# A change to a kernel

A Trainium2 kernel in raw Bass. Each change is traced through the code before it is run; then its result is given, and at the end why.

## The inputs

From the reference program:

~~~python
kernel_name = 'mk_vit_tower_cls_d1_tok_img512_r4_04ffef'
~~~

The reference program's inputs, by name, type and shape:

~~~text
x: float32 [64, 2, 104, 104]
cls_tok: float32 [1, 1, 128]
L0_tok_gamma: float32 [10, 104, 104]
L0_tok_beta: float32 [10, 104, 104]
L0_tok_W: float32 [128, 10, 8, 8]
L0_tok_b: float32 [128]
L0_attn_x_mark_enc: float32 [32, 128, 4]
L0_attn_x_dec: float32 [32, 64, 128]
L0_attn_x_mark_dec: float32 [32, 64, 4]
L0_attn_edge_index: int32 [2, 1024]
L0_attn_W1: float32 [1, 4]
L0_attn_b1: float32 [4]
L0_attn_W2: float32 [4, 4]
L0_attn_b2: float32 [4]
L0_attn_Wp: float32 [128, 640]
L0_attn_bp: float32 [128]
L0_ffn_ln_g: float32 [128]
L0_ffn_ln_b: float32 [128]
L0_ffn_Wq: float32 [128, 128]
L0_ffn_Wk: float32 [128, 128]
L0_ffn_Wv: float32 [128, 128]
L0_ffn_Wo: float32 [128, 128]
L0_ffn_qn_g: float32 [64]
L0_ffn_kn_g: float32 [64]
L0_ffn_gate_W: float32 [128, 8]
L0_ffn_gate_b: float32 [8]
L0_ffn_W1: float32 [8, 128, 512]
L0_ffn_b1: float32 [8, 512]
L0_ffn_W2: float32 [8, 512, 128]
L0_ffn_b2: float32 [8, 128]
~~~

## The kernel

This version passes the check below. Parts that the changes do not touch are left out, as marked.

~~~python
from contextlib import ExitStack
import concourse.bass as bass
from concourse import mybir
F32 = mybir.dt.float32
F16 = mybir.dt.float16
I32 = mybir.dt.int32
ALU = mybir.AluOpType
ACT = mybir.ActivationFunctionType
AX = mybir.AxisListType
B, C, S = 64, 2, 104
HP, PATCH = 4, 8
NP = S // PATCH
# ... lines 13 to 15 left out
D = 128
TOK = NP * NP + 1
NB = 4
G = B // NB
T = NB * TOK
TH = T // 2
QC = TOK // 2
TILES = T // QC
H, DH = 2, 64
E, FF = 8, 512
CH = FF // D
SLOTS = E * CH
LAG = 2
EPS_TOK, EPS_LN, EPS_L2 = 1e-7, 1e-5, 1e-12
EDGES = 1024
# ... lines 31 to 36 stand in the diff
CELLS = NG1 * NG1
R1, R0 = 4, 3
COL_B1, COL_TB, COL_BP, COL_LNG, COL_LNB, COL_CLS, COL_QN, COL_KN = 0, 32, 33, 34, 35, 36, 37, 38
PACK_A = {"gamma": SHIFTS * NP * NP, "conv_w": SHIFTS * D}
PACK_B = {"beta": SHIFTS * NP * NP, "cols": 39, "scal": 28, "wp": 5 * D, "wv_t": D, "wo": D, "wq": D,
          "wk": D, "gate_w": E, "gate_b": E, "b2": D}
def vit_tower(nc, cells1, cells0, pack_a, pack_b, edge, w1, w2, out):
    with ExitStack() as ctx:
        def sb(name, shape, dt=F32):
            return ctx.enter_context(nc.sbuf_tensor(name, shape, dt))
        def sem(name):
            return ctx.enter_context(nc.semaphore(name))
        bank = [ctx.enter_context(nc.psum_tensor(f"pair{i}", [128, 2, 512], F32)) for i in range(4)]
        hid_ps = bank[0:2]
        eo_ps = bank[2]
        fr_ps = bank[3]
        def flat(pair):
            return pair[:, :, :].rearrange("p b n -> p (b n)")
        def halves(ps):
            return ps[:, :, 0:TH]
        def two(ap):
            return ap.rearrange("p (b n) -> p b n", b=2)
# ... lines 59 to 71 left out
        gate_ws, gate_bs, b2_s = packs["gate_w"], packs["gate_b"][0:QC, :], packs["b2"][0:E, :]
        area = sb("area", [128, AREA])
        stage_all = sb("stage_sb", [128, NST * FF])
        stage = [stage_all[:, i * FF:(i + 1) * FF] for i in range(NST)]
        ident = sb("ident", [128, 128])
        ident16 = sb("ident16", [128, 128], F16)
        mean_m = sb("mean_m", [128, 128])
        count_m = sb("count_m", [128, 128])
        head_m = sb("head_m", [128, 128])
        mask = sb("mask", [QC, QC], mybir.dt.bfloat16)
        identb = sb("identb", [QC, QC], mybir.dt.bfloat16)
        conv_u = sb("conv_u", [128, NP * NP])
        conv_b = sb("conv_b", [128, NP * NP])
        adj_t = sb("adj_t", [128, 128])
# ... lines 86 to 92 stand in the diff
        edge_f = sb("edge_f", [128, 2 * EK])
        deg = sb("deg", [128, 4])
        stat = sb("stat", [128, 8 * B])
        img = sb("img", [128, 2 * B])
        rq = sb("rq", [QC, NB * 4])
        qn = sb("qn", [QC, NB * 4])
        mx = sb("mx", [QC, NB * 4])
        nbias = sb("nbias", [QC, NB * 4])
# ... lines 101 to 104 left out
        gts = sb("gts", [QC, TILES * E])
        gm = sb("gm", [QC, TILES * 2])
        gt_t = sb("gt_t", [E, T])
        gate_dram = nc.dram_tensor("gate_scratch", (E, T), F32, kind="Internal").ap()
        at = [0]
        def take(n, whole=area):
            at[0] += n
            return whole[:, at[0] - n:at[0]]
        N1, N0 = NG1 * B, NP * B
        row1 = [take(N1) for _ in range(R1)]
        row0 = [take(N0) for _ in range(R0)]
        sq1 = [take(N1) for _ in range(2)]
        sq0 = [take(N0) for _ in range(2)]
        ax1, as1, ax0, as0 = take(N1), take(N1), take(N0), take(N0)
        xg = [[take(N0) for _ in range(SHIFTS)] for _ in range(2)]
        assert at[0] <= AREA
        at[0] = 0
        oh = take(2 * EK * D // 2, stage_all).bitcast(F16)
# ... lines 123 to 138 stand in the diff
        yh, yl = take(T // 2).bitcast(F16), take(T // 2).bitcast(F16)
        assert at[0] <= AREA, at[0]
        consts_ready, pack_a_in, pack_b_in, edge_in = map(sem, ("consts_ready", "pack_a_in", "pack_b_in", "edge_in"))
        row1_in = [sem(f"row1_in{k}") for k in range(R1)]
        row0_in = [sem(f"row0_in{k}") for k in range(R0)]
        xsum_done, xsq_done, sqsum1_done, sqsum0_done = map(
            sem, ("xsum_done", "xsq_done", "sqsum1_done", "sqsum0_done"))
        fix_step, fixed = map(sem, ("fix_step", "fixed"))
        wstage_in, whi_done, wlo_done = map(sem, ("wstage_in", "whi_done", "wlo_done"))
        pe_prep, act_prep, dve_prep, pool_prep = map(sem, ("pe_prep", "act_prep", "dve_prep", "pool_prep"))
# ... lines 149 to 161 stand in the diff
        yh_ready, yl_ready = map(sem, ("yh_ready", "yl_ready"))
        logit_ps, lg_step, lge_ready, gate_step = map(sem, ("logit_ps", "lg_step", "lge_ready", "gate_step"))
        gt_ps, gt_ready, gate_out = map(sem, ("gt_ps", "gt_ready", "gate_out"))
        gate_in = [sem(f"gate_in{n}") for n in range(2)]
# ... lines 166 to 172 stand in the diff
            return two(ht[:, bass.ds(g * T, T)])
        SCORE = H * 3 * QC
        def score_at(h, c):
            return h * 3 * QC + c * QC, (c + 1) * QC
        def score_ps_at(b):
            return hid_ps[b // 2][0:QC, :, (b % 2) * 3 * QC:(b % 2 + 1) * 3 * QC]
# ... lines 179 to 184 left out
        def _(sp):
# ... lines 186 to 210 left out
            def gates(g, later=True):
                sp.wait_ge(gt_ready, g + 1)
                sp.dma_start(gate_dram, gt_t[:, :]).then_inc(gate_out, 16)
                sp.wait_ge(gate_out, 16 * (g + 1))
                if later:
                    sp.wait_ge(tmp_ready, g * E)
                for n in range(2):
                    e0, e1 = n * (E // 2), (n + 1) * (E // 2)
                    sp.dma_start(gbc[:, e0 * T:e1 * T], gate_dram[e0:e1, :].rearrange("e t -> (e t)")
                                 .partition_broadcast(128)).then_inc(gate_in[n], 16)
# ... lines 221 to 230 left out
        def _(pool):
# ... lines 232 to 299 left out
        def _(act):
            act.dma_start(edge_i[:, :], edge).then_inc(edge_in, 16)
            act.dma_start(packs["pack_b"][:, :], pack_b).then_inc(pack_b_in, 16)
            def prep_evac():
                act.wait_ge(pe_prep, 1)
                nc.scalar.activation(conv_u[:, :], hid_ps[0][:, 0, 0:NP * NP], ACT.Copy).then_inc(act_prep, 1)
                nc.scalar.activation(conv_b[:, :], hid_ps[0][:, 1, 0:NP * NP], ACT.Identity,
                                     bias=col(COL_TB)).then_inc(act_prep, 1)
                act.wait_ge(dve_prep, 1)
                nc.scalar.activation(deg[:, 1:2], deg[:, 0:1], ACT.Sqrt).then_inc(act_prep, 1)
                act.wait_ge(pe_prep, 4)
                nc.scalar.activation(adj, eo_ps[:, 0, 0:128], ACT.Copy).then_inc(act_prep, 1)
                act.wait_ge(pe_prep, 6)
                nc.scalar.activation(gcn_c[:, :], eo_ps[:, 0, 128:129], ACT.Identity,
                                     bias=col(COL_BP)).then_inc(act_prep, 1)
# ... lines 315 to 321 stand in the diff
                    act.wait_ge(sqsum1_done, a - 1)
                nc.scalar.activation(sq1[a % 2], row1[a % R1], ACT.Square).then_inc(xsq_done, 1)
            def squares0(p):
                act.wait_ge(row0_in[p % R0], 16 * (p // R0 + 1))
                if p >= 2:
                    act.wait_ge(sqsum0_done, p - 1)
                nc.scalar.activation(sq0[p % 2], row0[p % R0], ACT.Square).then_inc(xsq_done, 1)
# ... lines 329 to 341 left out
            tokens_out(NP - 1)
            act.wait_ge(pack_b_in, 16)
            nc.scalar.activation(ht[:, :].rearrange("p (b t) -> p t b", t=TOK)[:, 0, :],
                                 col(COL_CLS).broadcast_to([128, B]), ACT.Copy).then_inc(tok_done, 1)
            act.wait_ge(stat_step, 14)
            nc.scalar.activation(stat[:, 5 * B:6 * B], stat[:, 4 * B:5 * B], ACT.Sqrt, bias=eps[:, 0:1]).then_inc(act_stat, 1)
            for i in range(2 * E):
                act.wait_ge(wstage_in, 16 * (i + 1))
# ... lines 350 to 393 stand in the diff
                    for h in range(H):
                        n = 4 * b + 2 * c + h
                        o0, w = score_at(h, c)
                        nc.scalar.activation(probs[:, b * SCORE + o0:b * SCORE + o0 + w],
# ... lines 398 to 414 stand in the diff
                n = g * SLOTS + slot
                act.wait_ge(hid_ps_ready, n + 1)
                if slot >= 2:
                    act.wait_ge(hlo_ready, n - 1)
                nc.scalar.activation(two(hid[slot % 2]), halves(hid_ps[slot % 2]), ACT.Gelu_apprx_tanh,
                                     bias=col(COL_B1 + slot)).then_inc(hid_ready, 1)
                if slot % 2:
                    if slot >= 3:
# ... lines 423 to 436 stand in the diff
        def _(pe):
            mm, tr = nc.tensor.matmul, nc.tensor.transpose
            pe.wait_ge(consts_ready, 1)
            pe.wait_ge(pack_a_in, 16)
            pe.wait_ge(pack_b_in, 16)
            def prepare():
                for n, src in enumerate((gam, beta)):
                    for s in range(SHIFTS):
                        last = mm(hid_ps[0][:, n, 0:NP * NP], conv_w[:, s * D:(s + 1) * D],
# ... lines 446 to 461 left out
                for h in range(H):
                    last = mm(eo_ps[:, 1, 0:D] if h == 0 else hid_ps[0][:, 0, 0:D], wv_t[h * DH:(h + 1) * DH, :],
# ... lines 464 to 468 left out
                for h in range(H):
                    last = mm(eo_ps[:, 0, 2 * D + 2:2 * D + 3], wvo[:, h * D:(h + 1) * D], col(COL_LNB),
                              start=(h == 0), stop=(h == H - 1))
                last.then_inc(pe_prep, 1)
            def conv(p):
# ... lines 474 to 476 left out
                for s in range(SHIFTS):
                    for a, b in ((0, 512), (512, N0)):
                        last = mm(flat(fr_ps)[:, a:b], conv_w[:, s * D:(s + 1) * D], xg[p % 2][s][:, a:b],
# ... lines 480 to 486 left out
            mm(hid_ps[0][:, 0, 0:2 * B], count_m[:, :], stat[:, 0:2 * B], start=True, stop=True).then_inc(pe_stat, 1)
            pe.wait_ge(tok_done, NP + 1)
            pe.wait_ge(wlo_done, 2 * E)
            def both(lhs, rhs, start=True, stop=True):
# ... lines 491 to 550 stand in the diff
                    for c in range(2):
                        w = (c + 1) * QC
                        mm(ps[:, h, c * QC:c * QC + w], qs[p, (2 * b + c) * QC:(2 * b + c + 1) * QC],
                           kb[p, b * TOK:b * TOK + w], start=True, stop=False)
                        last = mm(ps[:, h, c * QC + w - QC:c * QC + w], identb[:, :], mask[:, :], start=False, stop=True)
                last.then_inc(score_ps, 1)
            def turn_probs(g, b, later):
                pe.wait_ge(p_ready, g * NB + b + 1)
                if b >= 2:
                    pe.wait_ge(pt_ready, g * NB + b - 1)
                elif later:
                    pe.wait_ge(tmp_ready, g * E)
                for n in range(3 * H):
                    last = tr(eo_ps[0:QC, b % 2, n * QC:(n + 1) * QC],
                              probs[:, b * SCORE + n * QC:b * SCORE + (n + 1) * QC], ident[0:QC, 0:QC])
# ... lines 566 to 612 stand in the diff
                    pe.wait_ge(yl_ready, g + 1)
                elif slot >= 2 and slot % 2 == 0:
                    pe.wait_ge(hid_ready, n - 1)
                elif slot >= 2:
                    pe.wait_ge(hhi_act, g * (SLOTS // 2) + (slot - 1) // 2)
                w = slice(slot * D, (slot + 1) * D)
                for i, (lhs, rhs) in enumerate(((w1h, yh), (w1h, yl), (w1l, yh))):
                    for j in range(2):
                        last = mm(hid_ps[slot % 2][:, j, 0:TH], lhs[:, w], rhs[:, j * TH:(j + 1) * TH],
                                  start=(i == 0), stop=(i == 2))
                last.then_inc(hid_ps_ready, 1)
            def experts_out(g, m):
                n = g * SLOTS + m
                pe.wait_ge(hlo_ready, n + 1)
                if m and m % CH == 0:
                    pe.wait_ge(tmp_ready, g * E + m // CH)
                w = slice(m * D, (m + 1) * D)
                for i, (lhs, rhs) in enumerate(((w2h, hh[m % 3]), (w2h, hl[m % 3]), (w2l, hh[m % 3]))):
                    for j in range(2):
# ... lines 632 to 651 stand in the diff
        def _(dve):
            v = nc.vector
            def prepare():
                dve.wait_ge(pe_prep, 2)
                v.tensor_reduce(deg[:, 0:1], hid_ps[1][:, 0, 0:D], AX.X, ALU.add).then_inc(dve_prep, 1)
                dve.wait_ge(act_prep, 3)
                v.reciprocal(deg[:, 2:3], deg[:, 1:2]).then_inc(dve_prep, 1)
                dve.wait_ge(dve_prep, 2)
# ... lines 660 to 685 left out
            for p in range(NP):
# ... lines 687 to 693 left out
                for s, (src, c0) in enumerate(((row0[p % R0], 0), (lower, 0), (lower, 1), (upper, 0), (upper, 1))):
                    gv = gam_v[:, s, p, :].unsqueeze(2).broadcast_to([128, NP, B])
                    last = v.tensor_tensor(xg[p % 2][s].rearrange("p (j b) -> p j b", b=B),
# ... lines 697 to 727 left out
            v.reciprocal(img[:, 0:B], stat[:, 5 * B:6 * B]).then_inc(stat_step, 1)
            dve.wait_ge(stat_step, 15)
            v.scalar_tensor_tensor(img[:, B:2 * B], stat[:, 2 * B:3 * B], -1.0, img[:, 0:B],
                                   ALU.mult, ALU.mult).then_inc(stat_step, 1)
            dve.wait_ge(stat_step, 16)
# ... lines 733 to 740 stand in the diff
                                               ALU.mult, ALU.add).then_inc(fix_step, 1)
                    for b in range(NB):
                        dve.wait_ge(fix_step, NB * g + (b + 1))
                        h_b = ht[:, bass.ds(g * T + (b * TOK + 1), NP * NP)]
# ... lines 745 to 778 stand in the diff
                ps = hid_ps[m][0:QC, :, 0:2 * 3 * QC].rearrange("p h (i n) -> p i h n", i=2)
                for c in range(2):
                    v.tensor_reduce(mx4[:, c], ps[:, :, :, c * QC:(2 * c + 1) * QC],
                                    AX.X, ALU.max).then_inc(max_ready, 1)
                dve.wait_ge(max_ready, 2 * (g * (NB // 2) + m + 1))
                v.scalar_tensor_tensor(nbias[:, 8 * m:8 * m + 8], mx[:, 8 * m:8 * m + 8], -1.0,
                                       rq[:, 8 * m:8 * m + 8], ALU.mult, ALU.mult).then_inc(nb_ready, 1)
            def normalise(g, b):
# ... lines 787 to 789 left out
                for c in range(2):
                    for h in range(H):
                        o0, w = score_at(h, c)
                        p = probs[:, b * SCORE + o0:b * SCORE + o0 + w]
                        n = 4 * b + 2 * c + h
                        last = v.tensor_scalar(p, p, rs[:, n:n + 1], None, ALU.mult)
                last.then_inc(p_ready, 1)
            def turned(g, b):
                dve.wait_ge(pt_ps, g * NB + b + 1)
# ... lines 799 to 815 stand in the diff
                v.tensor_tensor(yl, y32, yh, ALU.subtract).then_inc(yl_ready, 1)
                dve.wait_ge(logit_ps, g + 1)
                lg3 = lg[:, :].rearrange("p (t e) -> p t e", e=E)
                v.tensor_tensor(lg3, eo_ps[0:QC, 0, 0:TILES * E].rearrange("p (t e) -> p t e", e=E),
                                gate_bs.unsqueeze(1).broadcast_to([QC, TILES, E]), ALU.add).then_inc(lg_step, 1)
                dve.wait_ge(lg_step, 3 * g + 1)
                v.tensor_reduce(gm[:, 0:TILES], lg3, AX.X, ALU.max).then_inc(lg_step, 1)
# ... lines 823 to 828 stand in the diff
                dve.wait_ge(gate_step, 3 * g + 1)
                v.reciprocal(gm[:, 0:TILES], gm[:, TILES:2 * TILES]).then_inc(gate_step, 1)
                dve.wait_ge(gate_step, 3 * g + 2)
# ... lines 832 to 845 stand in the diff
                if slot >= 3:
                    dve.wait_ge(chunk_used, n - 2)
                if slot % 2:
                    dve.wait_ge(hhi_act, g * (SLOTS // 2) + (slot + 1) // 2)
                else:
                    v.tensor_copy(hh[slot % 3], hid[slot % 2]).then_inc(hhi_dve, 1)
                    dve.wait_ge(hhi_dve, g * (SLOTS // 2) + slot // 2 + 1)
                v.tensor_tensor(hl[slot % 3], hid[slot % 2], hh[slot % 3], ALU.subtract).then_inc(hlo_ready, 1)
            def weigh(g, e):
                dve.wait_ge(chunk_used, g * SLOTS + (e + 1) * CH)
                dve.wait_ge(gate_in[e // (E // 2)], 16 * (g + 1))
                if e >= 2:
                    dve.wait_ge(acc_step, g * E + e - 1)
                v.tensor_tensor(two(tmp[e % 2]), halves(eo_ps), two(gbc[:, e * T:(e + 1) * T]),
                                ALU.mult).then_inc(tmp_ready, 1)
            def expert_slot(g, slot):
                if slot < SLOTS:
# ... lines 863 to 879 stand in the diff
    from concourse.bass_utils import run_bass_kernel_spmd
    def a(name):
        return np.asarray(inputs[name])
    def pack(layout, parts):
        for name, n in layout.items():
            assert parts[name].shape == (128, n), name
# ... lines 886 to 917 left out
~~~

## The check

Each version is built for the chip and then run in the instruction-level simulator with its race detector on. The run must end, and the outputs must be finite and agree with the reference within bounds. A version can fail by a data race, a semaphore race, a deadlock, NaN or inf, wrong values, a read of memory that it has not written, or a refusal by the build. The simulator fills memory that was never written with NaN and refuses most reads of bytes that still belong to an earlier tile.

## Change 1, to the kernel above

~~~diff
--- before.py
+++ after.py
@@ -31,6 +31,9 @@
 EK = EDGES // 128
 NST = 4
 AREA = 22444
+QK_SLOTS = {7: "q", 10: "k", 29: "sums"}
+EARLY_SLOTS = {4: "fix", 13: "mean", 14: "dev", 15: "sq"}
+GATE_SLOTS = {2: "turn", 4: "bias"}
 MASKED = -1e30
 COUNT = C * SHIFTS * S * S
 KP = C * PATCH * PATCH
@@ -86,7 +89,7 @@
         gcn_m = sb("gcn_m", [128, 4 * D])
         gcn_c = sb("gcn_c", [128, 1])
         wvo = sb("wvo", [128, H * D])
-        att_b = sb("att_b", [128, 3])
+        att_b = sb("att_b", [128, 4])
         gq = sb("gq", [128, 2])
         eps = sb("eps", [128, 4])
         edge_i = sb("edge_i", [128, 2 * EK], I32)
@@ -123,16 +126,16 @@
         iota_f, adj_n, adj = (take(D, stage_all) for _ in range(3))
         assert at[0] <= NST * FF
         at[0] = 0
-        dev, sq, std = take(T), take(T), take(T)
-        probs = area[0:QC, 0:NB * 6 * QC]
-        h1 = take(4 * T)
-        vp = h1[0:QC, 0:NB * 512]
-        rst, xh, qs, kb, sqq = (take(T) for _ in range(5))
-        fix = sqq[:, 0:NB * NP * NP]
+        dev, sq, h1 = take(T), take(T), take(4 * T)
+        sqk, fix = h1[:, 0:T], h1[:, T:T + NB * NP * NP]
+        rst, krst, xh, qs, kb, sqq = (take(T) for _ in range(6))
         hid = [take(T) for _ in range(2)]
         hh = [take(T // 2).bitcast(F16) for _ in range(3)]
         hl = [take(T // 2).bitcast(F16) for _ in range(3)]
         gbc = take(E * T)
+        vp = gbc[0:QC, 0:NB * 512]
+        probs = gbc[0:QC, NB * 512:NB * (512 + 6 * QC)]
+        assert NB * (512 + 6 * QC) <= (E - 1) * T
         tmp = [take(T) for _ in range(2)]
         pt = [take(6 * QC) for _ in range(2)]
         y32, acc = take(T), take(T)
@@ -149,13 +152,13 @@
         stat_step, act_stat, pe_stat, mul_done = map(sem, ("stat_step", "act_stat", "pe_stat", "mul_done"))
         conv_done, tok_done = map(sem, ("conv_done", "tok_done"))
         mean_ps, dev_ready, sq_ready, var_ps = map(sem, ("mean_ps", "dev_ready", "sq_ready", "var_ps"))
-        std_ready, rst_ready, xh_ready = map(sem, ("std_ready", "rst_ready", "xh_ready"))
+        ln1_ready, rst_ready, xh_ready = map(sem, ("ln1_ready", "rst_ready", "xh_ready"))
         g_ps, h1_ready, gcn_ps, h2_ready = map(sem, ("g_ps", "h1_ready", "gcn_ps", "h2_ready"))
         mean2_ps, dev2_ready, sq2_ready, var2_ps = map(sem, ("mean2_ps", "dev2_ready", "sq2_ready", "var2_ps"))
-        std2_ready, rst2_ready, hx_ready = map(sem, ("std2_ready", "rst2_ready", "hx_ready"))
+        ln2_ready, rst2_ready, hx_ready = map(sem, ("ln2_ready", "rst2_ready", "hx_ready"))
         q_ps, q_ready, k_ps, k_ready = map(sem, ("q_ps", "q_ready", "k_ps", "k_ready"))
-        ss_ready, ss_ps, ssd_ready = map(sem, ("ss_ready", "ss_ps", "ssd_ready"))
-        krst_ready, qk_ready = map(sem, ("krst_ready", "qk_ready"))
+        ss_ready, ss_ps, ssln_ready = map(sem, ("ss_ready", "ss_ps", "ssln_ready"))
+        krst_ready, kn_ready = map(sem, ("krst_ready", "kn_ready"))
         vp_ps, vp_ready, score_ps, max_ready = map(sem, ("vp_ps", "vp_ready", "score_ps", "max_ready"))
         nb_ready, exp_ready, rs_ready, p_ready = map(sem, ("nb_ready", "exp_ready", "rs_ready", "p_ready"))
         pt_ps, pt_ready, pv_ps, y_ready = map(sem, ("pt_ps", "pt_ready", "pv_ps", "y_ready"))
@@ -166,7 +169,7 @@
         hid_ps_ready, hid_ready, hhi_act, hhi_dve = map(sem, ("hid_ps_ready", "hid_ready", "hhi_act", "hhi_dve"))
         hlo_ready, chunk_used, tmp_ready, acc_step = map(sem, ("hlo_ready", "chunk_used", "tmp_ready", "acc_step"))
         b2_ps, acc_init, out_done = map(sem, ("b2_ps", "acc_init", "out_done"))
-        PREP_PE, PREP_ACT, PREP_POOL, PREP_DVE = 8, 8, 15 + 1 + 2 * EK, 22
+        PREP_PE, PREP_ACT, PREP_POOL, PREP_DVE = 8, 9, 15 + 1 + 2 * EK, 22
         def col(n):
             return cols[:, n:n + 1]
         def tokens(g):
@@ -315,7 +318,10 @@
                 nc.scalar.activation(wvo[:, 0:D], eo_ps[:, 1, 0:D], ACT.Copy).then_inc(act_prep, 1)
                 nc.scalar.activation(wvo[:, D:2 * D], hid_ps[0][:, 0, 0:D], ACT.Copy).then_inc(act_prep, 1)
                 act.wait_ge(pe_prep, 8)
-                nc.scalar.activation(att_b[:, :], eo_ps[:, 0, 256:259], ACT.Copy).then_inc(act_prep, 1)
+                nc.scalar.activation(att_b[:, 0:3], eo_ps[:, 0, 256:259], ACT.Copy).then_inc(act_prep, 1)
+                act.wait_ge(dve_prep, PREP_DVE)
+                nc.scalar.activation(att_b[:, 3:4], eo_ps[:, 0, 256:257], ACT.Identity,
+                                     scale=gq[:, 1:2]).then_inc(act_prep, 1)
             def squares1(a):
                 act.wait_ge(row1_in[a % R1], 16 * (a // R1 + 1))
                 if a >= 2:
@@ -350,44 +356,54 @@
                 hi = w1h if i < E else w2h
                 j = i % E
                 nc.scalar.activation(hi[:, j * FF:(j + 1) * FF], stage[i % NST], ACT.Copy).then_inc(whi_done, 1)
-            def front(g, slot):
-                if slot == 2:
+            def early(g, step):
+                if step == "sq":
                     act.wait_ge(dev_ready, g + 1)
                     nc.scalar.activation(sq, dev, ACT.Square).then_inc(sq_ready, 1)
-                if slot == 4:
+            def graph(g, step):
+                if step == "ln1":
                     act.wait_ge(var_ps, g + 1)
-                    nc.scalar.activation(two(std), halves(fr_ps), ACT.Sqrt, bias=eps[:, 1:2]).then_inc(std_ready, 1)
-                if slot in (7, 8):
+                    nc.scalar.activation(two(rst), halves(fr_ps), ACT.Ln, bias=eps[:, 1:2]).then_inc(ln1_ready, 1)
+                    act.wait_ge(ln1_ready, g + 1)
+                    nc.scalar.activation(rst, rst, ACT.Exp, scale=-0.5).then_inc(rst_ready, 1)
+                if step == "relu":
                     act.wait_ge(g_ps, g + 1)
-                    for c in (0, 1) if slot == 7 else (2, 3):
+                    for c in range(4):
                         nc.scalar.activation(two(h1[:, c * T:(c + 1) * T]), halves(fr_ps), ACT.Relu,
                                              bias=scal[:, 4 + c:5 + c], scale=scal[:, c:c + 1]).then_inc(h1_ready, 1)
-                if slot == 16:
+                if step == "sq2":
                     act.wait_ge(dev2_ready, g + 1)
                     nc.scalar.activation(sq, dev, ACT.Square).then_inc(sq2_ready, 1)
-                if slot == 18:
+                if step == "ln2":
                     act.wait_ge(var2_ps, g + 1)
-                    nc.scalar.activation(two(std), halves(fr_ps), ACT.Sqrt, bias=eps[:, 2:3],
-                                         scale=1.0 + EPS_LN).then_inc(std2_ready, 1)
-                if slot == 21:
+                    nc.scalar.activation(two(rst), halves(fr_ps), ACT.Ln, bias=eps[:, 2:3],
+                                         scale=1.0 + EPS_LN).then_inc(ln2_ready, 1)
+                    act.wait_ge(ln2_ready, g + 1)
+                    nc.scalar.activation(rst, rst, ACT.Exp, scale=-0.5).then_inc(rst2_ready, 1)
+            def queries_keys(g, step):
+                if step == "q":
                     act.wait_ge(q_ps, g + 1)
-                    nc.scalar.activation(two(qs), halves(fr_ps), ACT.Identity, bias=att_b[:, 0:1]).then_inc(q_ready, 1)
-                if slot == 23:
+                    nc.scalar.activation(two(sqq), halves(fr_ps), ACT.Square, bias=att_b[:, 0:1]).then_inc(ss_ready, 1)
+                    nc.scalar.activation(two(qs), halves(fr_ps), ACT.Identity, bias=att_b[:, 3:4],
+                                         scale=gq[:, 1:2]).then_inc(q_ready, 1)
+                if step == "k":
                     act.wait_ge(k_ps, g + 1)
+                    nc.scalar.activation(two(sqk), halves(fr_ps), ACT.Square, bias=att_b[:, 1:2]).then_inc(ss_ready, 1)
                     nc.scalar.activation(two(kb), halves(fr_ps), ACT.Identity, bias=att_b[:, 1:2]).then_inc(k_ready, 1)
-                if slot == 24:
-                    act.wait_ge(q_ready, g + 1)
-                    nc.scalar.activation(sqq, qs, ACT.Square).then_inc(ss_ready, 1)
-                    act.wait_ge(k_ready, g + 1)
-                    nc.scalar.activation(sq, kb, ACT.Square).then_inc(ss_ready, 1)
-                if slot == 26:
+                if step == "norms":
                     act.wait_ge(ss_ps, g + 1)
-                    nc.scalar.activation(two(std), halves(fr_ps), ACT.Sqrt, bias=eps[:, 3:4]).then_inc(ssd_ready, 1)
-                    nc.scalar.activation(qn[:, :], fr_ps[0:QC, 0, TH:TH + NB * 4], ACT.Sqrt,
-                                         bias=eps[0:QC, 3:4]).then_inc(ssd_ready, 1)
-            def values_evac(g, b):
+                    nc.scalar.activation(two(krst), halves(fr_ps), ACT.Ln, bias=eps[:, 3:4]).then_inc(ssln_ready, 1)
+                    nc.scalar.activation(qn[:, :], fr_ps[0:QC, 0, TH:TH + NB * 4], ACT.Ln,
+                                         bias=eps[0:QC, 3:4]).then_inc(ssln_ready, 1)
+                    act.wait_ge(ssln_ready, 2 * (g + 1))
+                    nc.scalar.activation(krst, krst, ACT.Exp, scale=-0.5).then_inc(krst_ready, 1)
+                    nc.scalar.activation(rq[:, :], qn[:, :], ACT.Exp, scale=-0.5).then_inc(krst_ready, 1)
+            def values_evac(g, b, later):
                 act.wait_ge(vp_ps, g * NB + b + 1)
-                nc.scalar.activation(vp[:, b * 512:(b + 1) * 512], fr_ps[0:QC, b % 2, :], ACT.Copy).then_inc(vp_ready, 1)
+                if b == 0 and later:
+                    act.wait_ge(tmp_ready, g * E - 1)
+                nc.scalar.activation(vp[:, b * 512:(b + 1) * 512], hid_ps[b // 2][0:QC, b % 2, :],
+                                     ACT.Copy).then_inc(vp_ready, 1)
             def exps(g, b):
                 act.wait_ge(nb_ready, g * (NB // 2) + b // 2 + 1)
                 for c in range(2):
@@ -398,17 +414,26 @@
                                              score_ps_at(b)[:, h, c * QC:c * QC + w], ACT.Exp,
                                              bias=nbias[:, n:n + 1], scale=rq[:, n:n + 1],
                                              accum_out=sm[:, n:n + 1]).then_inc(exp_ready, 1)
-            def attention(g):
-                values_evac(g, 0)
-                values_evac(g, 1)
+            def attention(g, later, ahead):
+                queries_keys(g, "norms")
+                values_evac(g, 0, later)
+                values_evac(g, 1, later)
+                if ahead:
+                    graph(g + 1, "ln1")
+                values_evac(g, 2, later)
+                values_evac(g, 3, later)
                 exps(g, 0)
                 exps(g, 1)
-                values_evac(g, 2)
-                values_evac(g, 3)
+                if ahead:
+                    graph(g + 1, "relu")
                 exps(g, 2)
                 exps(g, 3)
+                if ahead:
+                    graph(g + 1, "sq2")
                 act.wait_ge(pv_ps, NB * (g + 1))
-                nc.scalar.activation(two(y32), halves(fr_ps), ACT.Identity, bias=att_b[:, 2:3]).then_inc(y_ready, 1)
+                nc.scalar.activation(two(y32), halves(hid_ps[0]), ACT.Identity, bias=att_b[:, 2:3]).then_inc(y_ready, 1)
+                if ahead:
+                    graph(g + 1, "ln2")
                 act.wait_ge(lg_step, 3 * (g + 1))
                 nc.scalar.activation(lge[:, :], lg[:, :], ACT.Exp).then_inc(lge_ready, 1)
             def experts(g, slot):
@@ -423,14 +448,25 @@
                         act.wait_ge(chunk_used, n - 2)
                     nc.scalar.activation(two(hh[slot % 3]), halves(hid_ps[slot % 2]), ACT.Gelu_apprx_tanh,
                                          bias=col(COL_B1 + slot)).then_inc(hhi_act, 1)
-            for slot in range(SLOTS):
-                front(0, slot)
-            attention(0)
-            with act.Fori(1, G) as g:
+            def ffn(g, ahead):
                 for slot in range(SLOTS):
-                    experts(g - 1, slot)
-                    front(g, slot)
-                attention(g)
+                    experts(g, slot)
+                    if slot in QK_SLOTS:
+                        queries_keys(g + 1, QK_SLOTS[slot])
+                    if ahead and slot in EARLY_SLOTS:
+                        early(g + 2, EARLY_SLOTS[slot])
+            early(0, "sq")
+            for step in ("ln1", "relu", "sq2", "ln2"):
+                graph(0, step)
+            queries_keys(0, "q")
+            queries_keys(0, "k")
+            early(1, "sq")
+            attention(0, False, True)
+            with act.Fori(1, G - 1) as g:
+                ffn(g - 1, True)
+                attention(g, True, True)
+            ffn(G - 2, False)
+            attention(G - 1, True, False)
             for slot in range(SLOTS):
                 experts(G - 1, slot)
         @block.tensor
@@ -491,60 +527,66 @@
                 for j in range(2):
                     last = mm(fr_ps[:, j, 0:TH], lhs, rhs[:, j, :], start=start, stop=stop)
                 return last
-            def front(g, slot, first=False):
-                if slot == 1:
+            def early(g, step, later=True):
+                if step == "mean":
                     pe.wait_ge(fixed, g + 1)
-                    if not first:
-                        pe.wait_ge(acc_init, g)
+                    if later:
+                        pe.wait_ge(k_ready, g)
                     both(mean_m[:, :], tokens(g)).then_inc(mean_ps, 1)
-                if slot == 3:
+            def graph(g, step):
+                if step == "var":
                     pe.wait_ge(sq_ready, g + 1)
                     both(mean_m[:, :], two(sq)).then_inc(var_ps, 1)
-                if slot == 6:
+                if step == "edges":
                     pe.wait_ge(xh_ready, g + 1)
                     both(adj_t[:, :], two(xh)).then_inc(g_ps, 1)
-                if slot == 9:
+                if step == "plain":
                     pe.wait_ge(h1_ready, 4 * (g + 1))
                     both(wp_t[:, 0:D], two(xh), stop=False)
-                if 10 <= slot < 14:
-                    c = slot - 10
-                    last = both(gcn_m[:, c * D:(c + 1) * D], two(h1[:, c * T:(c + 1) * T]),
-                                start=False, stop=(c == 3))
-                    if c == 3:
+                if step in range(4):
+                    last = both(gcn_m[:, step * D:(step + 1) * D], two(h1[:, step * T:(step + 1) * T]),
+                                start=False, stop=(step == 3))
+                    if step == 3:
                         last.then_inc(gcn_ps, 1)
-                if slot == 15:
+                if step == "mean2":
                     pe.wait_ge(h2_ready, g + 1)
                     both(mean_m[:, :], tokens(g)).then_inc(mean2_ps, 1)
-                if slot == 17:
+                if step == "var2":
                     pe.wait_ge(sq2_ready, g + 1)
                     both(mean_m[:, :], two(sq)).then_inc(var2_ps, 1)
-                if slot == 20:
+            def queries_keys(g, step, later=True, ahead=True):
+                if step == "q":
                     pe.wait_ge(hx_ready, g + 1)
+                    if later:
+                        pe.wait_ge(acc_init, g)
                     both(wq_s, two(xh)).then_inc(q_ps, 1)
-                if slot == 22:
+                if step == "k":
                     pe.wait_ge(q_ready, g + 1)
                     both(wk_s, two(xh)).then_inc(k_ps, 1)
-                if slot == 25:
+                if step == "sums":
                     pe.wait_ge(k_ready, g + 1)
                     pe.wait_ge(ss_ready, 2 * (g + 1))
-                    both(head_m[:, :], two(sq))
+                    if ahead:
+                        pe.wait_ge(dev_ready, g + 2)
+                    both(head_m[:, :], two(sqk))
                     for t in range(TILES):
                         last = mm(fr_ps[0:QC, 0, TH + 2 * t:TH + 2 * t + 2], sqq[:, t * QC:(t + 1) * QC],
                                   head_m[:, 0:DH + 1:DH], start=True, stop=True)
                     last.then_inc(ss_ps, 1)
-            def values(g, b):
-                if b < 2:
-                    pe.wait_ge(ssd_ready, 2 * (g + 1))
-                else:
-                    pe.wait_ge(vp_ready, g * NB + b - 1)
+            def values(g, b, later):
+                if b == 0 and later:
+                    pe.wait_ge(hid_ready, g * SLOTS - 1)
+                if b == 2 and later:
+                    pe.wait_ge(hhi_act, g * (SLOTS // 2))
                 for k in range(2):
                     t = 2 * b + k
-                    last = mm(fr_ps[0:QC, b % 2, k * H * D:(k + 1) * H * D], xh[:, t * QC:(t + 1) * QC], wvo[:, :],
-                              start=True, stop=True)
+                    last = mm(hid_ps[b // 2][0:QC, b % 2, k * H * D:(k + 1) * H * D], xh[:, t * QC:(t + 1) * QC],
+                              wvo[:, :], start=True, stop=True)
                 last.then_inc(vp_ps, 1)
             def scores(g, b):
                 if b == 0:
-                    pe.wait_ge(qk_ready, 2 * (g + 1))
+                    pe.wait_ge(kn_ready, g + 1)
+                pe.wait_ge(vp_ready, g * NB + 2 * (b // 2) + 2)
                 ps = score_ps_at(b)
                 for h in range(H):
                     p = slice(h * DH, (h + 1) * DH)
@@ -566,47 +608,64 @@
                 last.then_inc(pt_ps, 1)
             def weigh(g, b):
                 pe.wait_ge(pt_ready, g * NB + b + 1)
-                if b == 0:
-                    pe.wait_ge(vp_ready, NB * (g + 1))
                 for k in range(2):
                     for h in range(H):
                         v0 = b * 512 + k * H * D + h * D
                         p0 = h * 3 * QC + k * TOK
                         y0 = (b % 2) * TOK
-                        last = mm(fr_ps[:, b // 2, y0 + k * QC:y0 + TOK], vp[:, v0:v0 + D],
+                        last = mm(hid_ps[0][:, b // 2, y0 + k * QC:y0 + TOK], vp[:, v0:v0 + D],
                                   pt[b % 2][0:QC, p0:p0 + TOK - k * QC],
                                   start=(k == 0 and h == 0), stop=(k == 1 and h == H - 1))
                 last.then_inc(pv_ps, 1)
-            def attention(g, later):
-                values(g, 0)
-                values(g, 1)
+            def gates(g, step):
+                if step == "turn":
+                    pe.wait_ge(gate_step, 3 * (g + 1))
+                    for t in range(TILES):
+                        b, m = t // NB, t % NB
+                        last = tr(fr_ps[0:E, b, m * QC:(m + 1) * QC], gts[:, t * E:(t + 1) * E], ident[0:QC, 0:QC])
+                    last.then_inc(gt_ps, 1)
+                if step == "bias":
+                    pe.wait_ge(gt_ready, g + 1)
+                    both(b2_s, two(gt_t[:, :])).then_inc(b2_ps, 1)
+            def attention(g, later, ahead):
+                if not later:
+                    values(g, 0, later)
+                    values(g, 1, later)
+                values(g, 2, later)
+                values(g, 3, later)
+                if ahead:
+                    pe.wait_ge(ssln_ready, 2 * (g + 1))
+                    graph(g + 1, "var")
                 scores(g, 0)
                 scores(g, 1)
                 scores(g, 2)
                 scores(g, 3)
-                values(g, 2)
-                values(g, 3)
+                if ahead:
+                    graph(g + 1, "edges")
                 turn_probs(g, 0, later)
                 turn_probs(g, 1, later)
+                if ahead:
+                    graph(g + 1, "plain")
                 weigh(g, 0)
+                weigh(g, 1)
+                if ahead:
+                    graph(g + 1, 0)
+                    graph(g + 1, 1)
                 turn_probs(g, 2, later)
-                weigh(g, 1)
                 turn_probs(g, 3, later)
+                if ahead:
+                    graph(g + 1, 2)
+                    graph(g + 1, 3)
                 weigh(g, 2)
                 weigh(g, 3)
+                if ahead:
+                    graph(g + 1, "mean2")
                 pe.wait_ge(y_ready, g + 1)
                 pe.wait_ge(pt_ready, NB * (g + 1))
                 for t in range(TILES):
                     last = mm(eo_ps[0:QC, 0, t * E:(t + 1) * E], y32[:, t * QC:(t + 1) * QC], gate_ws,
                               start=True, stop=True)
                 last.then_inc(logit_ps, 1)
-                pe.wait_ge(gate_step, 3 * (g + 1))
-                for t in range(TILES):
-                    b, m = t // NB, t % NB
-                    last = tr(eo_ps[0:E, b, D + m * QC:D + (m + 1) * QC], gts[:, t * E:(t + 1) * E], ident[0:QC, 0:QC])
-                last.then_inc(gt_ps, 1)
-                pe.wait_ge(gt_ready, g + 1)
-                both(b2_s, two(gt_t[:, :])).then_inc(b2_ps, 1)
             def experts_in(g, slot):
                 n = g * SLOTS + slot
                 if slot == 0:
@@ -632,20 +691,40 @@
                         last = mm(eo_ps[:, j, 0:TH], lhs[:, w], rhs[:, j * TH:(j + 1) * TH],
                                   start=(m % CH == 0 and i == 0), stop=(m % CH == CH - 1 and i == 2))
                 last.then_inc(chunk_used, 1)
-            for slot in range(SLOTS):
-                front(0, slot, first=True)
-            attention(0, False)
-            with pe.Fori(1, G) as g:
+            def ffn(g, ahead):
                 for slot in range(SLOTS + LAG):
                     if slot < SLOTS:
-                        experts_in(g - 1, slot)
-                        front(g, slot)
+                        experts_in(g, slot)
+                        if slot == 0:
+                            graph(g + 1, "var2")
+                        if slot in GATE_SLOTS:
+                            gates(g, GATE_SLOTS[slot])
+                        if slot in QK_SLOTS:
+                            queries_keys(g + 1, QK_SLOTS[slot], ahead=ahead)
+                        if ahead and slot in EARLY_SLOTS:
+                            early(g + 2, EARLY_SLOTS[slot])
+                    else:
+                        values(g + 1, slot - SLOTS, True)
                     if slot >= LAG:
-                        experts_out(g - 1, slot - LAG)
-                attention(g, True)
+                        experts_out(g, slot - LAG)
+            early(0, "mean", later=False)
+            for step in ("var", "edges", "plain", 0, 1, 2, 3, "mean2", "var2"):
+                graph(0, step)
+            queries_keys(0, "q", later=False)
+            queries_keys(0, "k")
+            early(1, "mean")
+            queries_keys(0, "sums")
+            attention(0, False, True)
+            with pe.Fori(1, G - 1) as g:
+                ffn(g - 1, True)
+                attention(g, True, True)
+            ffn(G - 2, False)
+            attention(G - 1, True, False)
             for slot in range(SLOTS + LAG):
                 if slot < SLOTS:
                     experts_in(G - 1, slot)
+                    if slot in GATE_SLOTS:
+                        gates(G - 1, GATE_SLOTS[slot])
                 if slot >= LAG:
                     experts_out(G - 1, slot - LAG)
         @block.vector
@@ -733,8 +812,8 @@
             dve.wait_ge(act_prep, PREP_ACT)
             dve.wait_ge(tok_done, NP + 1)
             dve.wait_ge(conv_done, NP)
-            def front(g, slot):
-                if slot == 0:
+            def early(g, step):
+                if step == "fix":
                     for b in range(NB):
                         v.scalar_tensor_tensor(fix[:, b * NP * NP:(b + 1) * NP * NP], conv_u[:, :],
                                                img[:, bass.ds(g * NB + (B + b), 1)], conv_b[:, :],
@@ -745,34 +824,27 @@
                         last = v.scalar_tensor_tensor(h_b, h_b, img[:, bass.ds(g * NB + b, 1)],
                                                       fix[:, b * NP * NP:(b + 1) * NP * NP], ALU.mult, ALU.add)
                     last.then_inc(fixed, 1)
-                if slot == 1:
+                if step == "dev":
                     dve.wait_ge(mean_ps, g + 1)
                     v.tensor_tensor(two(dev), tokens(g), halves(fr_ps), ALU.subtract).then_inc(dev_ready, 1)
-                if slot == 5:
-                    dve.wait_ge(std_ready, g + 1)
-                    v.reciprocal(rst, std).then_inc(rst_ready, 1)
+            def graph(g, step):
+                if step == "xh":
                     dve.wait_ge(rst_ready, g + 1)
                     v.tensor_tensor(xh, dev, rst, ALU.mult).then_inc(xh_ready, 1)
-                if slot == 14:
+                if step == "h2":
                     dve.wait_ge(gcn_ps, g + 1)
                     v.scalar_tensor_tensor(tokens(g), halves(fr_ps), gcn_c[:, 0:1], tokens(g),
                                            ALU.add, ALU.add).then_inc(h2_ready, 1)
-                if slot == 15:
+                if step == "dev2":
                     dve.wait_ge(mean2_ps, g + 1)
                     dve.wait_ge(h2_ready, g + 1)
                     v.tensor_tensor(two(dev), tokens(g), halves(fr_ps), ALU.subtract).then_inc(dev2_ready, 1)
-                if slot == 19:
-                    dve.wait_ge(std2_ready, g + 1)
-                    v.reciprocal(rst, std).then_inc(rst2_ready, 1)
+                if step == "hx":
                     dve.wait_ge(rst2_ready, g + 1)
                     v.scalar_tensor_tensor(xh, dev, col(COL_LNG), rst, ALU.mult, ALU.mult).then_inc(hx_ready, 1)
-                if slot == 27:
-                    dve.wait_ge(ssd_ready, 2 * (g + 1))
-                    v.reciprocal(rst, std).then_inc(krst_ready, 1)
-                    v.reciprocal(rq[:, :], qn[:, :]).then_inc(krst_ready, 1)
-                    dve.wait_ge(krst_ready, 2 * (g + 1))
-                    v.tensor_tensor(kb, kb, rst, ALU.mult).then_inc(qk_ready, 1)
-                    v.tensor_scalar(qs, qs, gq[:, 1:2], None, ALU.mult).then_inc(qk_ready, 1)
+            def keys_norm(g):
+                dve.wait_ge(krst_ready, 2 * (g + 1))
+                v.tensor_tensor(kb, kb, krst, ALU.mult).then_inc(kn_ready, 1)
             def maxima(g, m):
                 dve.wait_ge(score_ps, (g * (NB // 2) + m + 1) * 2)
                 mx4 = mx[:, 8 * m:8 * m + 8].rearrange("p (i c h) -> p c i h", c=2, h=H)
@@ -799,17 +871,25 @@
                 if b >= 2:
                     dve.wait_ge(pv_ps, g * NB + b - 1)
                 v.tensor_copy(pt[b % 2][0:QC, :], eo_ps[0:QC, b % 2, 0:SCORE]).then_inc(pt_ready, 1)
-            def attention(g, later):
+            def attention(g, later, ahead):
+                keys_norm(g)
+                if ahead:
+                    dve.wait_ge(vp_ps, NB * (g + 1))
+                    graph(g + 1, "xh")
                 maxima(g, 0)
                 maxima(g, 1)
                 normalise(g, 0)
                 normalise(g, 1)
                 turned(g, 0)
+                turned(g, 1)
                 normalise(g, 2)
-                turned(g, 1)
                 normalise(g, 3)
+                if ahead:
+                    graph(g + 1, "h2")
                 turned(g, 2)
                 turned(g, 3)
+                if ahead:
+                    graph(g + 1, "dev2")
                 dve.wait_ge(y_ready, g + 1)
                 v.tensor_copy(yh, y32).then_inc(yh_ready, 1)
                 dve.wait_ge(yh_ready, g + 1)
@@ -823,6 +903,8 @@
                 dve.wait_ge(lg_step, 3 * g + 2)
                 v.tensor_tensor(lg3, lg3, gm[:, 0:TILES].unsqueeze(2).broadcast_to([QC, TILES, E]),
                                 ALU.subtract).then_inc(lg_step, 1)
+                if ahead:
+                    graph(g + 1, "hx")
                 dve.wait_ge(lge_ready, g + 1)
                 lge3 = lge[:, :].rearrange("p (t e) -> p t e", e=E)
                 v.tensor_reduce(gm[:, TILES:2 * TILES], lge3, AX.X, ALU.add).then_inc(gate_step, 1)
@@ -832,14 +914,17 @@
                 v.tensor_tensor(gts[:, :].rearrange("p (t e) -> p t e", e=E), lge3,
                                 gm[:, 0:TILES].unsqueeze(2).broadcast_to([QC, TILES, E]),
                                 ALU.mult).then_inc(gate_step, 1)
-                dve.wait_ge(gt_ps, g + 1)
-                if later:
-                    dve.wait_ge(gate_out, 16 * g)
-                v.tensor_copy(two(gt_t[:, :]), eo_ps[0:E, :, D:D + TH]).then_inc(gt_ready, 1)
-                dve.wait_ge(b2_ps, g + 1)
-                if later:
-                    dve.wait_ge(out_done, 16 * g)
-                v.tensor_tensor(two(acc), halves(fr_ps), tokens(g), ALU.add).then_inc(acc_init, 1)
+            def gates(g, step, later):
+                if step == "turn":
+                    dve.wait_ge(gt_ps, g + 1)
+                    if later:
+                        dve.wait_ge(gate_out, 16 * g)
+                    v.tensor_copy(two(gt_t[:, :]), halves(fr_ps)[0:E]).then_inc(gt_ready, 1)
+                if step == "bias":
+                    dve.wait_ge(b2_ps, g + 1)
+                    if later:
+                        dve.wait_ge(out_done, 16 * g)
+                    v.tensor_tensor(two(acc), halves(fr_ps), tokens(g), ALU.add).then_inc(acc_init, 1)
             def experts(g, slot):
                 n = g * SLOTS + slot
                 dve.wait_ge(hid_ready, n + 1)
@@ -863,17 +948,28 @@
                     experts(g, slot)
                 if slot >= LAG and (slot - LAG) % CH == CH - 1:
                     weigh(g, (slot - LAG) // CH)
-            for slot in range(SLOTS):
-                front(0, slot)
-            attention(0, False)
-            with dve.Fori(1, G) as g:
+            def ffn(g, ahead, later=True):
                 for slot in range(SLOTS + LAG):
-                    expert_slot(g - 1, slot)
-                    if slot < SLOTS:
-                        front(g, slot)
-                attention(g, True)
-            for slot in range(SLOTS + LAG):
-                expert_slot(G - 1, slot)
+                    expert_slot(g, slot)
+                    if slot in GATE_SLOTS:
+                        gates(g, GATE_SLOTS[slot], later)
+                    if ahead and slot in EARLY_SLOTS:
+                        early(g + 2, EARLY_SLOTS[slot])
+            early(0, "fix")
+            early(0, "dev")
+            for step in ("xh", "h2", "dev2", "hx"):
+                graph(0, step)
+            early(1, "fix")
+            early(1, "dev")
+            attention(0, False, True)
+            ffn(0, True, later=False)
+            attention(1, True, True)
+            with dve.Fori(2, G - 1) as g:
+                ffn(g - 1, True)
+                attention(g, True, True)
+            ffn(G - 2, False)
+            attention(G - 1, True, False)
+            ffn(G - 1, False)
 def kernel(**inputs):
     import numpy as np
     import concourse.bacc as bacc
~~~

### Trace

1. Hunks in order.
   - Slot tables are added.
   - `att_b` grows to 4 columns.
   - Area map: `std` goes, `krst` arrives, `sqk` and `fix` go into `h1`, `vp` and `probs` into `gbc`.
   - Semaphores are renamed (`ln1_ready`, `ln2_ready`, `ssln_ready`, `kn_ready`). `PREP_ACT` becomes 9.
   - ACT: an extra `att_b` column; Sqrt becomes Ln then Exp; graph(g+1) sits inside attention(g); q/k and early steps sit inside the FFN.
   - PE: values and PV move from `fr_ps` to `hid_ps`; gate transposes move from `eo_ps` to `fr_ps`; steps are interleaved.
   - DVE: the same interleaving, with a peeled loop starting at 2.

2. Space. T=680, TH=340, QC=85, G=16. `dev, sq, h1` take 6T, the six tiles 6T, `hid` 2T, `hh` and `hl` 3T, `gbc` 8T, `tmp` 2T, `pt` 1020, `y32, acc` 2T, `yh, yl` T. That is 30T + 1020 = 21420 of 22444. `probs` ends at 4*(512+510)=4088, under the asserted 7T=4760. `fix` is h1[680:1356] and `sqk` is h1[0:680], so they are disjoint.

3. Loop coverage. ACT and PE run attention(0), then g=1..14 with ffn(0..13) and attention(1..14), then ffn(14), attention(15) and the last experts. DVE peels ffn(0) and attention(1), loops 2..14, then ffn(14), attention(15), ffn(15). `early(g + 2)` covers 2..15; 0 and 1 come up front. The PE tail calls `gates(G - 1, ...)`, matching DVE ffn(15). The counts agree.

4. Who frees `fr_ps` inside ffn(g)?
   - Slot 0: var2(g+1) waits `sq2_ready`, which follows DVE's dev2 read.
   - Slot 2: the transposes wait `gate_step` 3(g+1). That follows `lge_ready`, which ACT issues after its ln2 read. They occupy 4*85=340 columns per bank.
   - Slot 4: b2 waits `gt_ready`, the DVE copy.
   - Slot 7: q waits `acc_init` at g+1, set at slot 4.
   - Slot 10: k waits `q_ready`. ACT's Square read comes before its Identity read on the strict FIFO queue, and the increment is on the later one.
   - Slot 13: mean(g+2) waits `k_ready` g+2, which k(g+1) supplies.
   - Slot 29: sums(g+1) waits `dev_ready` g+3, which dev(g+2) at slot 14 supplies.
   The chain is closed, including `early(1, "mean")` before sums(0), which waits `dev_ready` 2.

5. `fr_ps` inside attention(g). var(g+1) waits `ssln_ready` 2(g+1), after both Ln reads. edges waits `xh_ready`, after the ln1 read. plain waits all four relus. gcn accumulates with start=False, while the matmuls between write `eo_ps` and `hid_ps[0]`, other banks, so its bits survive. mean2 waits `h2_ready`.

6. `hid_ps`. values(g+1,0) at slot 32 waits `hid_ready` (g+1)*32-1, which is slot 30, the last even one. values(·,2) waits `hhi_act` at 16 per trip, the last odd one. scores(b) waits `vp_ready` 4g+2 or 4g+4 before overwriting. Does weigh(0), writing `hid_ps[0]` bank 0, meet exps(1), which reads the same pair? PE passed `turn_probs(g, 1)` first; that waits `p_ready` for b=1, which follows exps(1). The maxima reads precede `nb_ready`. weigh's dropped `vp_ready` wait is covered by scores(2), which waited for 4(g+1). experts_in(0) follows PE's `y_ready` wait.

7. `gbc` sharing. vp evacuation waits `tmp_ready` 8g-1, so experts 0..6 of the previous group are multiplied. Expert 7 reads from column 4760, beyond 4088. Both DMA halves had landed, since DVE waited `gate_in[0]` and `gate_in[1]` for the full 16 each. In the other direction, the gate DMA follows `gt_ready`, which follows `pv_ps`, `y_ready` and the logits, so probs and vp are dead.

8. SBUF reuse.
   - `xh(g+1)` waits `vp_ps` 4(g+1), so all values reads are done; q/k reads precede them. hx follows gcn.
   - `rst`: ln1 follows hx of the previous group through `q_ps`; ln2 follows xh through `dev2_ready`.
   - `sq(g+2)` at slot 15 follows ACT's wait on `var2_ps`, and k no longer uses `sq`.
   - `dev(g+2)` follows hx on DVE through its `mean_ps` wait, and sq2 by `rst2_ready`.
   - `fix` at slot 4 overwrites h1 chunk 1 after `gcn_ps`. `sqk` overwrites chunk 0 after `k_ps`. relu rewrites h1 after PE's sums and DVE's xh.

9. Deadlock in attention. ACT's ln1 needs PE var, which sits after values 3, whose banks are already free; scores come later. DVE turned(1) needs turn_probs(1), satisfied by normalise(1). DVE h2 needs gcn 3, behind turn_probs(3), which needs normalise(3), earlier on DVE. dev2 needs mean2, behind weigh(3), which needs turned(3), earlier. ACT sq2 needs dev2, and the y evacuation follows.

10. ACT ln2 needs var2 at PE ffn slot 0, behind experts_in(0), which waits `yl_ready`. DVE produces that after `y_ready`, which ACT issued before ln2. DVE hx waits `rst2_ready` before `lge_ready`, and ACT issues them in that order. No cycle.

11. FFN. DVE slot 2 waits `gt_ps`; PE slot 2 needs `gate_step` and the slot 0 hidden activation, both earlier. DVE slot 4 bias needs PE slot 4, which needs slot 2's `gt_ready`. weigh e=0 is at DVE slot 5, after `acc_init`. ACT slot 15 waits for DVE slot 14, which needs only ACT slot 14. PE slot 32 needs ACT slot 30, whose `hlo_ready` need is slot 28. These close. The SP and Pool loops are left out, but `gt_ready`, `out_done` and `tmp_ready` keep their relative order.

12. Algebra and operands. `qs` was (q+b)*gq; it is now gq*q + gq*b with `att_b[:, 3:4]` = gq*b. The Trainium skill page on ScalarE gives func(scale*in+bias), with per-partition pointers allowed. `sqq` squares the unscaled q+b, as before. exp(-0.5 ln(x+eps)) is the reciprocal root, and each bias is positive. The in-place Exp waits for its Ln.

13. Preparation. Column 3 waits `dve_prep` 22, the total, so `gq` exists; `eo_ps` column 256 is not rewritten until attention. Could DVE need `act_prep` 9 to reach 22? Its printed `PREP_ACT` wait comes after the statistics. Part of prepare is left out, and nothing printed makes a cycle.

14. Weighing. The riskiest access is vp and probs written over `gbc`. It is closed by `act.wait_ge(tmp_ready, g * E - 1)` with the 4088-against-4760 bound. No fault was found in the printed lines; the small remainder lies in the unseen prepare order and Ln/Exp accuracy. The forecast is a pass.

Verdict before the run: it passes the check (chance of passing: 87 in 100).

### Result

The version passed the check.

## Why change 1 passed

A near version deadlocked:

~~~text
DeadlockException: Deadlock detected!
simulate(): machine quiescent with 47 timeline(s) still parked — deadlock:
  core 0 I-209: parked on SemWait { wait: SyncWait { sync_type: semaphore, id: 176, ant_name: Some("gt_ready"), wait_mode: sem_ge_reg, wait_value: None, wait_reg: Some("SP_tmp_206") }, receive_overhead_ns: 0 }
  core 0 I-2458: parked on SemWait { wait: SyncWait { sync_type: semaphore, id: 181, ant_name: Some("hid_ready"), wait_mode: sem_ge_imm, wait_value: Some(449), wait_reg: None }, receive_overhead_ns: 29 }
~~~

From that version to this one:

~~~diff
--- before.py
+++ after.py
@@ -696,5 +696,5 @@
                     if slot < SLOTS:
                         experts_in(g, slot)
-                        if slot == 0 and ahead:
+                        if slot == 0:
                             graph(g + 1, "var2")
                         if slot in GATE_SLOTS:
~~~

The easiest place to break was the last trip. `ffn(G - 2, False)` must still run `graph(g + 1, "var2")` for group 15, because `attention(14, True, True)` already began that group's graph work. The guard `if slot == 0:` has no `ahead`, so PE raises `var2_ps` to 16 there.

The near version wrote `if slot == 0 and ahead:`. In ffn(14), `ahead` is False and `var2_ps` stays at 15. ACT's `graph(15, "ln2")` waits `var2_ps` for 16 inside attention(14), before any of ffn(14)'s Gelus, so `hid_ready` stays at 14*32 = 448. PE passes slots 0 and 1 and parks at slot 2 on n-1 = 450-1 = 449, the printed value. DVE likely stops at hx on `rst2_ready`, so `gates` never raises `gt_ready` to 15. That fits SP's parked wait, whose register value is not printed.

The rule comes from the code: ln2 for group g+1 is issued in attention(g), so its var2 must be issued in every ffn(g) with g up to 14. In that ffn, `ahead` governs only group g+2's early work and the `dev_ready` wait in the sums.

The trace in hindsight. The forecast was right. Step 10 decided it: it placed var2 at PE ffn slot 0 behind `yl_ready` and found no cycle. Step 3 counted the loops, but neither step ran var2 for ffn(14, False), the trip where the near version fails.

Step 11 is false in "which needs only ACT slot 14". DVE slot 14 also waits `chunk_used` at n-2, met by PE's slot 13, and `mean_ps` at g+3, also PE slot 13. Both come earlier, so the close stands.

The other sums recount: 21420, 4088 against 4760, `tmp_ready` 8g-1. Steps 11 to 13 leaned on unseen SP, Pool and prepare lines and on positive eps values. The pass settles those doubts for the checker, not for the chip.

To carry over. When a software pipeline is skewed across groups and its last trips are peeled with a flag, run the peeled trip by hand. For each step, check that the flag guards only the group that no longer exists, and that every wait issued one phase earlier still has its increment.
